# A change to a kernel

A Trainium2 kernel in raw Bass. Each change is traced through the code before it is run; then its result is given, and at the end why.

## The inputs

The reference program's inputs, by name, type and shape:

~~~text
x: float32 [64, 128, 256]
ctx_1024: float32 [64, 128, 256]
L0_xattn_Wq: float32 [256, 16]
L0_xattn_bq: float32 [16]
L0_xattn_Wout: float32 [256, 256]
L0_xattn_bout: float32 [256]
L0_ffn_w_gate: float32 [704, 256]
L0_ffn_w_up: float32 [704, 256]
L0_ffn_w_down: float32 [256, 704]
~~~

## The kernel

This version passes the check below. Parts that the changes do not touch are left out, as marked.

~~~python
from contextlib import ExitStack
import concourse.bass as bass
from concourse import mybir
ALU = mybir.AluOpType
ACT = mybir.ActivationFunctionType
AX = mybir.AxisListType
RMAX = bass.bass_isa.ReduceOp.max
F32 = mybir.dt.float32
F16 = mybir.dt.float16
BF16 = mybir.dt.bfloat16
U16 = mybir.dt.uint16
U32 = mybir.dt.uint32
P = 128
B, L, D = 64, 128, 256
DH = 16
HEADS = D // DH
FF = 704
K_TOP = 12
BLK = 16
NBX = D // BLK
NBH = FF // BLK
ROWS8 = L // HEADS
LN_EPS = 1e-5
KC = D // P
DCH = 2 * FF // P
LOCH = (FF + P - 1) // P
HALF = FF - (LOCH - 1) * P
UP = 1.0 + 2.0 ** -23
DOWN = 1.0 - 2.0 ** -23
SIXTH = UP / 6.0
TINY = 1e-12
# ... lines 32 to 34 left out
STICKY = 1.0 + 2.0 ** -9
GRID_SCALE, GRID_FLOOR = 512.0, 768.0
X_SCALE = 2.0 ** 11
W_TILES = 8
STEPS_A = B // W_TILES
UNITS = W_TILES // 2
GU_CH = 2 * FF // P
SEGS = [(256 * c, 256 * min(2, GU_CH - c)) for c in range(0, GU_CH, 2)] + [(256 * GU_CH + FF * j, FF) for j in range(2)]
WCOLS = 256 * GU_CH + 2 * FF
NP = B // 2
IH = BLK // 2
RUN_H, RUN_X = 2 * NBH, 2 * NBX
K_H, K_X, K_Q, K_S, K_W, K_R = 5, 3, 5, 2, 7, 3
FIRST, END = -6, NP + 3
N_PIECES = sum((n + RUN_H - 1) // P - n // P + 1 for n in range(0, 2 * FF, RUN_H))
def need(eng, sem, count):
    if not isinstance(count, int) or count > 0:
        eng.wait_ge(sem, count)
def high_half(ap):
    return ap.bitcast(U16).rearrange("p (n two) -> p n two", two=2)[:, :, 1]
def build(nc, x, ctx, wq, bq, wout, bout, w_gate, w_up, w_down, out):
    es = ExitStack()
    with es:
        def sb(name, shape, dt=F32):
            return es.enter_context(nc.sbuf_tensor(name, shape, dt))
        def sem(name):
            return es.enter_context(nc.semaphore(name))
        g_dram = nc.dram_tensor("g_scratch", [P, 2 * P], F32, kind="Internal").ap()
        w_dram = nc.dram_tensor("w_scratch", [P, 2 * P], F32, kind="Internal").ap()
        a_dram = nc.dram_tensor("a_scratch", [B * ROWS8, D], F32, kind="Internal").ap()
        xs = sb("xs", [P, B, D])
# ... lines 66 to 77 left out
        dT_hi = sb("dT_hi", [P, DCH, D], F16)
        dT_lo = sb("dT_lo", [P, LOCH, D], F16)
# ... lines 80 to 90 left out
        h_fac = sb("h_fac", [P, 1])
# ... lines 92 to 107 left out
        top = sb("top", [P, 2, 8])
# ... lines 109 to 115 left out
        s_bst = sb("s_bst", [P, 2, 2, 6])
        s_mv = sb("s_mv", [P, 2, 2, 2])
        s_ve = sb("s_ve", [P, 2, 2])
        s_r = sb("s_r", [P, 2, 2])
        s_nmr = sb("s_nmr", [P, 2, 2])
        x_bm = sb("x_bm", [P, 4, 2 * NBX])
        x_sh = sb("x_sh", [P, 2 * RUN_X], BF16)
        x_sl = sb("x_sl", [P, 2 * NBX], F16)
        h_bm = sb("h_bm", [P, 4, 2 * NBH])
        h_sh = sb("h_sh", [P, 2 * RUN_H], BF16)
        h_sl = sb("h_sl", [P, 2 * NBH], F16)
        hb = sb("hb", [P, 2 * FF])
        y_h = sb("y_h", [P, 2 * FF])
        h_t = sb("h_t", [P, 2 * FF], U16)
        h_c = sb("h_c", [P, 2 * FF], U16)
        x_t = sb("x_t", [P, 2 * D], U16)
        x_c = sb("x_c", [P, 2 * D], U16)
        sil = w_raw[:, 0:2 * FF].rearrange("p (a n) -> p a n", a=2)
        attn = w_raw[:, 2 * FF:2 * FF + 4 * D].rearrange("p (a n) -> p a n", a=2)
        xn = w_raw[:, 2 * FF + 4 * D:2 * FF + 6 * D]
        y_x = sb("y_x", [P, 2 * D])
# ... lines 137 to 141 left out
        ps = es.enter_context(nc.psum_tensor("ps", [P, 8, 512], F32))
        def bank(k):
            return ps[:, k, :]
        def bank16(k):
            return ps[:, k, :].bitcast(F16).rearrange("p (c n) -> p c n", n=P)
        s = {n: sem(n) for n in (
            "w_loaded", "small_loaded", "in_loaded0", "in_loaded1", "attn_loaded0", "attn_loaded1",
            "stored", "consts", "w_steps", "w_pool", "w_lo", "w_hi", "w_tr", "w_ev",
            "stats", "pool_a", "xn_a", "trx", "trc", "evx", "evc", "proj", "qk_ev", "qk_tr", "qkT_ev", "v_kept",
            "g_done", "g_ev", "g_io", "t_steps", "t_pe", "t_exp", "t_io", "a_io",
            "x1_done", "st_steps", "pool_st", "xn_ready", "x_steps", "x_sc", "x_sl", "x_trunc", "x4_steps", "lox",
            "h_steps", "h_sc", "h_sl", "h_trunc", "h4_steps", "loh", "o_done",
            "tb1", "tb2", "ev1", "ev2", "gate_done", "gu_done", "sil_done", "d_done")}
        in_loaded = [s["in_loaded0"], s["in_loaded1"]]
        attn_loaded = [s["attn_loaded0"], s["attn_loaded1"]]
        def pairs(eng, step, lo, hi, n0, n1):
            for i in range(lo, 2 * n0):
                step(i, i % 2)
            with eng.Fori(n0, n1) as n:
                step(n * 2, 0)
                step(n * 2 + 1, 1)
            for i in range(2 * n1, hi):
                step(i, i % 2)
        def on(i, lo, hi):
            return not isinstance(i, int) or lo <= i < hi
        def gu_out(i):
            p = i % 2
            return ps[:, 3 * p:3 * p + 3, :].rearrange("p k n -> p (k n)")
        def chunks_of(w, g):
            o, n = SEGS[g]
            r = RUN_H if n == FF else RUN_X
            return w[:, o:o + n].rearrange("p (c ih r) -> p c ih r", ih=IH, r=r)
        def runs_of(w, g):
            o, n = SEGS[g]
            r = RUN_H if n == FF else RUN_X
            return w[:, FF * (g % 2):FF * (g % 2) + n].rearrange("p (ih c r) -> p c ih r", ih=IH, r=r)
        def pair_ok(n):
            return 0 <= n < NP
        def tile_ok(i):
            return 0 <= i < B
        FILLS = []
        for part in range(2):
            for kc in range(KC):
                FILLS.append(("gu", part, kc, 0))
                FILLS.append(("gu", part, kc, 1))
        for part in range(2):
# ... lines 188 to 190 left out
        EARLY = 5
        def evacuate_weights(eng, fills):
            for f in fills:
                kind, part, a, b = FILLS[f]
                eng.wait_ge(s["w_tr"], f + 1)
                src = bank16(f % 4)
                if kind == "gu":
                    n0, n1 = (0, 8 * P) if b == 0 else (8 * P, 2 * FF)
                    last = eng.activation(guT[part][:, a, n0:n1], src.rearrange("p c n -> p (c n)")[:, 0:n1 - n0], ACT.Copy)
                else:
                    dst = (dT_hi if part == 0 else dT_lo)[:, a:a + b, :]
                    last = eng.activation(dst.rearrange("p c n -> p (c n)"),
                                          src.rearrange("p c n -> p (c n)")[:, 0:b * D], ACT.Copy)
                last.then_inc(s["w_ev"], 1)
        SEG_AT = {(0, 0): 0, (0, 2): 1, (1, 0): 2, (1, 2): 3, (6, 0): 4, (6, 2): 5, (7, 0): 6, (7, 1): 7}
        LOOP_A = (1, STEPS_A // 2)
        LOOP_B = (3, 29)
        block = es.enter_context(nc.Block())
        @block.sync
        def _(sp):
            def load(i, p):
                if on(i, 2, STEPS_A):
                    sp.wait_ge(s["trc"], (i - 1) * UNITS)
                sp.dma_start(xs[:, bass.ds(i * W_TILES, W_TILES), :],
                             x[bass.ds(i * W_TILES, W_TILES)].rearrange("b l d -> l b d")).then_inc(in_loaded[p], 16)
                sp.dma_start(ctx_sb[:, p], ctx[bass.ds(i * W_TILES, W_TILES)].rearrange("b l d -> l b d")
                             ).then_inc(in_loaded[p], 16)
            load(0, 0)
            for m, w in enumerate((w_gate, w_up)):
                for ih in range(IH):
                    n0 = m * FF + ih * RUN_H
                    at = n0
                    while at < n0 + RUN_H:
# ... lines 224 to 226 left out
                        src = bass.AP(w.tensor, row * D, [[BLK * D, n // 2], [D, 2], [1, D]])
                        sp.dma_start(w_raw[at - P * c:at - P * c + n, D * c:D * (c + 1)], src).then_inc(s["w_loaded"], 16)
                        at += n
            down_v = w_raw[:, 256 * GU_CH:WCOLS].rearrange("p (c n) -> p c n", n=FF)
# ... lines 231 to 252 left out
            def load_attn(n):
                if n >= 2:
                    sp.wait_ge(s["x1_done"], n - 1)
                for t in range(2):
                    row = (2 * n + t) * ROWS8 * D
                    sp.dma_start(attn[:, n % 2, t * D:(t + 1) * D], bass.AP(a_dram.tensor, row, [[0, HEADS], [D, ROWS8], [1, D]])
                                 ).then_inc(attn_loaded[n % 2], 16)
            def store(i):
                sp.wait_ge(s["o_done"], i + 1)
                sp.dma_start(out[i], xs[:, i, :]).then_inc(s["stored"], 16)
            for st in range(FIRST, END):
                if pair_ok(st + 6):
# ... lines 265 to 270 left out
        def _(pool):
            pool.memset(ident[:], 0.0).then_inc(s["consts"], 1)
            pool.memset(ones[:], 1.0).then_inc(s["consts"], 1)
            pool.memset(zeros[:], 0.0).then_inc(s["consts"], 1)
            pool.memset(neg_half[:], -0.5)
            pool.memset(neg_one[:], -1.0)
            pool.memset(eps_sb[:], LN_EPS).then_inc(s["consts"], 1)
            pool.wait_ge(s["consts"], 4)
            pool.affine_select(out=ident[:], in_=ident[:], compare_op=ALU.not_equal, fill=1.0, base=0,
                               pattern=[[-1, P]], channel_multiplier=1).then_inc(s["consts"], 1)
            pool.wait_ge(s["consts"], 5)
            pool.tensor_copy(ident16[:], ident[:]).then_inc(s["consts"], 1)
            def w_lo(g):
                pool.wait_ge(s["w_hi"], g + 1)
                pool.tensor_tensor(chunks_of(w_q[1], g), runs_of(hb, g), chunks_of(w_q[0], g), ALU.subtract
                                   ).then_inc(s["w_lo"], 1)
            def rstd(mv, ve, r, nmr, width, done, base):
                pool.tensor_tensor(nmr, mv[..., 0], neg_one[:, 0:width], ALU.mult)
                pool.tensor_tensor(ve, mv[..., 1], eps_sb[:, 0:width], ALU.add).then_inc(done, 1)
                pool.wait_ge(done, base + 1)
                pool.tensor_tensor(r, ve, neg_half[:, 0:width], ALU.pow).then_inc(done, 1)
                pool.wait_ge(done, base + 2)
                pool.tensor_tensor(nmr, nmr, r, ALU.mult).then_inc(done, 1)
            def step_a(i, p):
                pool.wait_ge(s["stats"], 2 * (i + 1))
                if on(i, 2, STEPS_A):
                    pool.wait_ge(s["xn_a"], UNITS * (i - 1))
                rstd(a_mv[:, p], a_ve[:, p], a_r[:, p], a_nmr[:, p], W_TILES, s["pool_a"], 3 * i)
            def keep_v(i, p):
                pool.wait_ge(s["qk_ev"], i + 1)
                pool.tensor_copy(v_all[:, bass.ds(i, 1), :], qk[:, p, 1:2, :]).then_inc(s["v_kept"], 1)
# ... lines 302 to 322 left out
            keep_v(STEPS_A - 1, 1)
            for st in range(FIRST, END):
                j, xa, a, b = st - 1, st + 2, st + 5, st + 4
                if pair_ok(xa):
                    pool.wait_ge(s["x_sc"], 2 * (xa + 1))
                    need(pool, s["lox"], xa)
                    pool.tensor_tensor(x_sl[:, :], x_bm[:, 3, :], x_sh[:, :].rearrange("p (b two) -> p b two", two=2)[:, :, 0],
                                       ALU.subtract).then_inc(s["x_sl"], 1)
                if pair_ok(j):
                    pool.wait_ge(s["h_sc"], 2 * (j + 1))
                    need(pool, s["loh"], j)
                    pool.tensor_tensor(h_sl[:, :], h_bm[:, 3, :], h_sh[:, :].rearrange("p (b two) -> p b two", two=2)[:, :, 0],
                                       ALU.subtract).then_inc(s["h_sl"], 1)
                    pool.wait_ge(s["h4_steps"], K_Q * (j + 1))
                    pool.wait_ge(s["h_sl"], j + 1)
                    need(pool, s["tb2"], 2 * st + 1 if j >= 2 else 0)
                    for t in range(2):
                        last = pool.tensor_tensor(
                            hq[:, j % 2, t, FF:2 * FF].rearrange("p (ih b il) -> p ih b il", ih=IH, il=2),
                            h_c[:, :].bitcast(F16).rearrange("p (ih t b il) -> p t ih b il", ih=IH, t=2, il=2)[:, t],
                            h_sl[:, t * NBH:(t + 1) * NBH].unsqueeze(1).unsqueeze(3).broadcast_to([P, IH, NBH, 2]), ALU.mult)
                    last.then_inc(s["loh"], 1)
                if pair_ok(xa):
                    pool.wait_ge(s["x4_steps"], K_Q * (xa + 1))
                    pool.wait_ge(s["x_sl"], xa + 1)
                    need(pool, s["tb2"], 2 * st + 2 if xa >= 2 else 0)
                    for t in range(2):
                        last = pool.tensor_tensor(
                            xq[:, xa % 2, t, 1, :].rearrange("p (ih b il) -> p ih b il", ih=IH, il=2),
                            x_c[:, :].bitcast(F16).rearrange("p (ih t b il) -> p t ih b il", ih=IH, t=2, il=2)[:, t],
                            x_sl[:, t * NBX:(t + 1) * NBX].unsqueeze(1).unsqueeze(3).broadcast_to([P, IH, NBX, 2]), ALU.mult)
                    last.then_inc(s["lox"], 1)
                if pair_ok(a):
                    pool.wait_ge(attn_loaded[a % 2], 32 * (a // 2 + 1))
                    x1 = xs[:, 2 * a:2 * a + 2, :].rearrange("p t n -> p (t n)")
                    pool.tensor_tensor(x1, x1, attn[:, a % 2, :], ALU.add).then_inc(s["x1_done"], 1)
                if pair_ok(b):
                    pool.wait_ge(s["st_steps"], K_S * (b + 1))
                    need(pool, s["xn_ready"], b - 1)
                    rstd(s_mv[:, b % 2], s_ve[:, b % 2], s_r[:, b % 2], s_nmr[:, b % 2], 2, s["pool_st"], b * K_R)
        @block.scalar
        def _(act):
            def w_hi(g):
                act.wait_ge(s["w_steps"], 7 + K_W * (g + 1))
                act.activation(chunks_of(w_q[0], g), runs_of(hb, g), ACT.Copy).then_inc(s["w_hi"], 1)
            def step_a(i, p):
                for u in range(UNITS):
# ... lines 370 to 382 left out
            def evac_x(m, p):
                act.wait_ge(s["trx"], m + 1)
                need(act, s["proj"], m - 1)
                act.activation(a_xT[:, p].rearrange("p c n -> p (c n)"), bank(p), ACT.Copy).then_inc(s["evx"], 1)
            pairs(act, step_a, 0, STEPS_A, LOOP_A[0], LOOP_A[1] - 1)
            evac_x(4 * STEPS_A - 1, 1)
            w_hi(len(SEGS) - 1)
            act.wait_ge(s["g_done"], STEPS_A)
            act.activation(g2[:, 0, :], bank(7)[:, 0:P], ACT.Copy).then_inc(s["g_ev"], 1)
            act.activation(g2[:, 1, :], bank(7)[:, 0:P], ACT.Copy).then_inc(s["g_ev"], 1)
            evacuate_weights(act, range(EARLY))
            act.wait_ge(s["t_steps"], 7)
            act.activation(wexp[:, 0, :], corr[:, 0, 0:P], ACT.Exp, bias=nmx[:, 0:1]).then_inc(s["t_exp"], 1)
            evacuate_weights(act, range(EARLY, len(FILLS)))
            act.preload_act_table(ACT.Silu)
            def scales(bm, sh, factor, done):
                act.activation(bm[:, 3, :], bm[:, 1, :], ACT.Copy, scale=factor).then_inc(done, 1)
                n = bm.shape[-1]
                act.activation(sh[:, :].rearrange("p (b two) -> p b two", two=2),
                               bm[:, 1, :].unsqueeze(2).broadcast_to([P, n, 2]), ACT.Copy, scale=factor).then_inc(done, 1)
            def split(t, c, y, done):
                top = high_half(y[:, :]).bitcast(BF16)
                act.activation(c[:, :].bitcast(BF16), top, ACT.Abs, scale=GRID_SCALE)
                act.activation(t[:, :].bitcast(F16), top, ACT.Copy, scale=STICKY).then_inc(done, 1)
            def ev1(i):
                act.wait_ge(s["tb1"], i - 3)
                act.activation(e1[:, :, :], bank16(6), ACT.Copy).then_inc(s["ev1"], 1)
            def ev2(i):
                c0, c1 = (0 if tile_ok(i - 4) else 3), (7 if tile_ok(i + 1) else 3)
                act.wait_ge(s["tb2"], i + 2)
                act.activation(e2[:, i % 2, c0:c1, :], bank16(6)[:, c0:c1, :], ACT.Copy).then_inc(s["ev2"], 1)
            def silu(i):
                act.wait_ge(s["gate_done"], i + 1)
                act.activation(sil[:, i % 2, :], gu_out(i)[:, 0:FF], ACT.Silu, scale=inv_gu[:, 0:1]).then_inc(s["sil_done"], 1)
            for st in range(FIRST, END):
                j, xa, xb = st - 1, st + 2, st + 3
                if pair_ok(xa):
                    act.wait_ge(s["x_steps"], K_X * xa + 2)
                    need(act, s["x4_steps"], K_Q * xa)
                    need(act, s["x_sl"], xa)
                    scales(x_bm, x_sh, X_SCALE * DOWN, s["x_sc"])
                if tile_ok(2 * st - 4):
                    ev1(2 * st)
                if pair_ok(j):
                    act.wait_ge(s["h_steps"], K_H * j + 4)
                    need(act, s["h4_steps"], K_Q * j)
                    need(act, s["h_sl"], j)
                    scales(h_bm, h_sh, h_fac[:, 0:1], s["h_sc"])
                if pair_ok(xa):
                    act.wait_ge(s["x4_steps"], K_Q * xa + 1)
                    need(act, s["lox"], xa)
                    split(x_t, x_c, y_x, s["x_trunc"])
                if tile_ok(2 * st - 4) or tile_ok(2 * st + 1):
                    ev2(2 * st)
                if pair_ok(j):
                    act.wait_ge(s["h4_steps"], K_Q * j + 1)
                    need(act, s["loh"], j)
                    split(h_t, h_c, y_h, s["h_trunc"])
                if tile_ok(2 * st):
                    silu(2 * st)
                if tile_ok(2 * st - 3):
                    ev1(2 * st + 1)
                if pair_ok(xb):
                    act.wait_ge(s["pool_st"], K_R * (xb + 1))
                    need(act, s["x4_steps"], K_Q * (xb - 1) + 1)
                    for t in range(2):
                        last = act.activation(xn[:, t * D:(t + 1) * D], xs[:, 2 * xb + t, :], ACT.Identity,
                                              scale=s_r[:, xb % 2, t:t + 1], bias=s_nmr[:, xb % 2, t:t + 1])
                    last.then_inc(s["xn_ready"], 1)
                if tile_ok(2 * st + 1):
                    silu(2 * st + 1)
# ... lines 454 to 456 left out
        def _(pe):
            pe.wait_ge(s["consts"], 6)
            pe.wait_ge(s["small_loaded"], 64)
            def project(m, p):
                u = p % UNITS
                for which, src, moved in ((0, a_xT, s["evx"]), (1, a_cT, s["evc"])):
                    pe.wait_ge(moved, m + 1)
                    for t in range(2):
                        col = which * P + (2 * u + t) * DH
                        for c in range(KC):
                            last = pe.matmul(bank(4 + p // UNITS)[:, col:col + DH], src[:, u % 2, 2 * t + c, :],
                                             wq_sb[:, c, :], start=(c == 0), stop=(c == KC - 1))
                last.then_inc(s["proj"], 1)
# ... lines 470 to 497 left out
            def transpose_qk(i, p):
                pe.wait_ge(s["qk_ev"], i + 1)
                for w in range(2):
                    last = pe.transpose(bank(6)[:, w * P:(w + 1) * P], qk[:, p, w, :], ident[:, :])
                last.then_inc(s["qk_tr"], 1)
            def add_g(i, first, final):
                pe.wait_ge(s["qkT_ev"], i + 1)
                pe.matmul(bank(7)[:, 0:P], qkT[:, 1, :], qkT[:, 0, :], start=first, stop=final).then_inc(s["g_done"], 1)
# ... lines 506 to 540 left out
            pe.wait_ge(s["qkT_ev"], STEPS_A)
            pe.matmul(bank(4)[:, 0:P], ones[:, :], dg[:, :], start=True, stop=True).then_inc(s["t_pe"], 1)
            for f in range(EARLY, len(FILLS)):
                transpose_weights(f)
# ... lines 545 to 556 left out
            def gu_bank(i, k):
                n0, n1 = 512 * k, min(512 * (k + 1), 2 * FF)
                dst = gu_out(i)[:, n0:n1]
                xt = e2[:, (i + 1) % 2, 3:7, :]
                for c in range(KC):
                    pe.matmul(dst, xt[:, c, :], guT[0][:, c, n0:n1], start=(c == 0), stop=False)
                    pe.matmul(dst, xt[:, c, :], guT[1][:, c, n0:n1], start=False, stop=False)
                    last = pe.matmul(dst, xt[:, KC + c, :], guT[0][:, c, n0:n1], start=False, stop=(c == KC - 1))
                return last
            def down(i):
# ... lines 567 to 570 left out
                for c in range(DCH):
                    if c == 8:
                        pe.wait_ge(s["ev2"], i + 2)
                    ht = e1[:, c, :] if c < 8 else e2[:, i % 2, c - 8, :]
                    last = pe.matmul(dst, ht, dT_hi[:, c, :], start=(c == 0), stop=(c == DCH - 1))
                    if c < LOCH - 1:
                        pe.matmul(dst, ht, dT_lo[:, c, :], start=False, stop=False)
                    elif c == LOCH - 1:
                        pe.matmul(dst, ht[0:HALF], dT_lo[0:HALF, c, :], start=False, stop=False)
                last.then_inc(s["d_done"], 1)
            pe.wait_ge(s["t_steps"], 16)
            pe.wait_ge(s["w_ev"], len(FILLS))
            for i in range(-1, B + 4):
                st, t, j, a = i // 2, i % 2, i - 4, i + 1
                if tile_ok(j):
                    pe.wait_ge(s["loh"], j // 2 + 1)
                    pe.wait_ge(s["h4_steps"], K_Q * (j // 2 + 1))
                    need(pe, s["ev2"], i + 1)
                    for k in range(8):
# ... lines 590 to 602 left out
                if tile_ok(a):
                    pe.wait_ge(s["lox"], a // 2 + 1)
                    pe.wait_ge(s["x4_steps"], K_Q * (a // 2 + 1))
                    for k in range(4):
                        last = pe.transpose(bank16(6)[:, 3 + k, :],
# ... lines 608 to 615 left out
        def _(dve):
            ws, n_gu = s["w_steps"], 256 * GU_CH // BLK
            def anchor(c):
                return dve.tensor_scalar(c.bitcast(BF16), c.bitcast(BF16), GRID_FLOOR, None, ALU.max)
            def offset(c, t):
                return dve.tensor_tensor(t.bitcast(F16), c.bitcast(BF16), t.bitcast(F16), ALU.subtract)
            def grid(c, t):
                return dve.tensor_tensor(c.bitcast(F16), c.bitcast(BF16), t.bitcast(F16), ALU.subtract)
# ... lines 624 to 667 left out
            def evac_qk(i, p):
                dve.wait_ge(s["proj"], UNITS * (i + 1))
                need(dve, s["v_kept"], i - 1)
                need(dve, s["qk_tr"], i - 1)
                dve.tensor_tensor(qk[:, p].rearrange("p w (t d) -> p (w t) d", d=DH),
                                  bank(4 + p)[:, 0:2 * P].rearrange("p (t d) -> p t d", d=DH),
                                  bq_bc[:, :].unsqueeze(1).broadcast_to([P, 2 * W_TILES, DH]), ALU.add
                                  ).then_inc(s["qk_ev"], 1)
            def evac_qkT(i):
                dve.wait_ge(s["qk_tr"], i + 1)
                need(dve, s["g_done"], i)
                dve.tensor_copy(qkT[:, :, :].rearrange("p w n -> p (w n)"), bank(6)[:, 0:2 * P]).then_inc(s["qkT_ev"], 1)
# ... lines 680 to 716 left out
            dve.tensor_scalar(h_tmp[:, 0:1], w_fac[:, 0:1], w_fac[:, 0:1], 2.0 ** (-5 - 26), ALU.mult, ALU.mult).then_inc(ws, 1)
            dve.tensor_scalar(h_tmp[:, 1:2], w_inv[:, 0:1], w_inv[:, 0:1], 2.0 ** (5 + 26), ALU.mult, ALU.mult).then_inc(ws, 1)
            dve.wait_ge(ws, wend + 2)
            dve.tensor_scalar(h_fac[:, 0:1], h_tmp[:, 0:1], DOWN, None, ALU.mult)
            dve.tensor_scalar(inv_out[:, :], w_inv[:, 1:2], h_tmp[:, 1:2], None, ALU.mult).then_inc(ws, 1)
            ts = s["t_steps"]
            big = 3.0e38
            dve.wait_ge(s["t_pe"], 1)
            dve.tensor_scalar(corr[:, 0, 0:P], bank(4)[:, 0:P], 1.0 / (B * DH), None, ALU.mult).then_inc(ts, 1)
            dve.memset(corr[:, 1, P:P + 4], big)
            dve.wait_ge(ts, 1)
            dve.max(top[:, 0, :], corr[:, 0, 0:P]).then_inc(ts, 1)
            dve.wait_ge(ts, 2)
            dve.match_replace(corr[:, 1, 0:P], top[:, 0, :], corr[:, 0, 0:P], -big).then_inc(ts, 1)
            dve.wait_ge(ts, 3)
            dve.max(top[:, 1, :], corr[:, 1, :]).then_inc(ts, 1)
            dve.wait_ge(ts, 4)
            dve.match_replace(corr[:, 2, :], top[:, 1, :], corr[:, 1, :], -big).then_inc(ts, 1)
            dve.wait_ge(ts, 5)
            dve.tensor_scalar(wexp[:, 1, :], corr[:, 2, 0:P], -big, None, ALU.is_equal).then_inc(ts, 1)
            dve.tensor_scalar(nmx[:, :], top[:, 0, 0:1], -1.0, None, ALU.mult).then_inc(ts, 1)
            dve.wait_ge(s["t_exp"], 1)
            dve.wait_ge(ts, 7)
            dve.tensor_tensor(wexp[:, 2, :], wexp[:, 0, :], wexp[:, 1, :], ALU.mult).then_inc(ts, 1)
            dve.wait_ge(ts, 8)
            dve.tensor_reduce(tsum[:, 0:1], wexp[:, 2, :], AX.X, ALU.add).then_inc(ts, 1)
            dve.wait_ge(ts, 9)
            dve.reciprocal(tsum[:, 1:2], tsum[:, 0:1]).then_inc(ts, 1)
            dve.wait_ge(ts, 10)
            dve.tensor_scalar(w2[:, 0, :], wexp[:, 2, :], tsum[:, 1:2], None, ALU.mult)
            dve.tensor_scalar(w2[:, 1, :], wexp[:, 2, :], tsum[:, 1:2], None, ALU.mult).then_inc(ts, 1)
            dve.wait_ge(s["t_pe"], 2)
            dve.tensor_copy(wp[:, :, :].rearrange("p h n -> p (h n)"), bank(5)).then_inc(ts, 1)
            for g in range(4):
                dve.wait_ge(s["t_pe"], 3 + g + (1 if g % 2 == 0 else 0))
                dve.tensor_tensor(a_sb[:, g, :], bank(6 + g // 2)[:, (g % 2) * D:(g % 2 + 1) * D], bout_bc[:, :],
                                  ALU.add).then_inc(ts, 1)
            hs, xst, h4, x4, stp = s["h_steps"], s["x_steps"], s["h4_steps"], s["x4_steps"], s["st_steps"]
            runs = "p (ih b il) -> p ih b il"
            def gate_up(i):
                dve.wait_ge(s["sil_done"], i + 1)
                dve.wait_ge(s["gu_done"], i + 1)
                h_v = hb[:, :].rearrange("p (ih t r) -> p t ih r", ih=IH, t=2)[:, i % 2]
                split = "p (ih r) -> p ih r"
                dve.scalar_tensor_tensor(out=h_v, in0=gu_out(i)[:, FF:2 * FF].rearrange(split, ih=IH), scalar=inv_gu[:, 0:1],
                                         in1=sil[:, i % 2, :].rearrange(split, ih=IH), op0=ALU.mult, op1=ALU.mult
                                         ).then_inc(hs, 1)
            def residual(i):
                dve.wait_ge(s["d_done"], i + 1)
                dve.scalar_tensor_tensor(out=xs[:, i, :], in0=bank(7)[:, (i % 2) * D:(i % 2 + 1) * D], scalar=inv_out[:, 0:1],
                                         in1=xs[:, i, :], op0=ALU.mult, op1=ALU.add).then_inc(s["o_done"], 1)
            for st in range(FIRST, END):
                j, xa, xb, b = st - 1, st + 2, st + 3, st + 4
                has_h, has_x, has_m, has_st = pair_ok(j), pair_ok(xa), pair_ok(xb), pair_ok(b)
                if has_h:
                    gate_up(2 * j + 1)
                    dve.wait_ge(hs, K_H * j + 2)
                    dve.tensor_reduce(h_bm[:, 0, :], hb[:, :].rearrange("p (ih b il) -> p b ih il", ih=IH, il=2), AX.XY,
                                      ALU.max, apply_absolute_value=True).then_inc(hs, 1)
                    dve.wait_ge(hs, K_H * j + 3)
                    need(dve, s["h_sc"], 2 * j)
                    dve.tensor_scalar(h_bm[:, 1, :], h_bm[:, 0, :], SIXTH, TINY, ALU.mult, ALU.max).then_inc(hs, 1)
                    dve.wait_ge(hs, K_H * j + 4)
                    dve.reciprocal(h_bm[:, 2, :], h_bm[:, 1, :]).then_inc(hs, 1)
                if has_x:
                    dve.wait_ge(xst, K_X * (xa + 1))
                    need(dve, s["x_trunc"], xa)
                    dve.tensor_tensor(y_x[:, :].rearrange(runs, ih=IH, il=2),
                                      xn.rearrange("p (b ih il) -> p ih b il", ih=IH, il=2),
                                      x_bm[:, 2, :].unsqueeze(1).unsqueeze(3).broadcast_to([P, IH, 2 * NBX, 2]), ALU.mult
                                      ).then_inc(x4, 1)
                if has_h:
                    dve.wait_ge(hs, K_H * (j + 1))
                    need(dve, s["h_trunc"], j)
                    dve.tensor_tensor(y_h[:, :].rearrange(runs, ih=IH, il=2), hb[:, :].rearrange(runs, ih=IH, il=2),
                                      h_bm[:, 2, :].unsqueeze(1).unsqueeze(3).broadcast_to([P, IH, 2 * NBH, 2]), ALU.mult
                                      ).then_inc(h4, 1)
                if has_x:
                    dve.wait_ge(s["x_trunc"], xa + 1)
                    anchor(x_c[:, :]).then_inc(x4, 1)
                if tile_ok(2 * st - 5):
                    residual(2 * st - 5)
                if has_x:
                    dve.wait_ge(x4, K_Q * xa + 2)
                    offset(x_c[:, :], x_t[:, :]).then_inc(x4, 1)
                    dve.wait_ge(x4, K_Q * xa + 3)
                    grid(x_c[:, :], x_t[:, :]).then_inc(x4, 1)
                    dve.wait_ge(x4, K_Q * xa + 4)
                    dve.wait_ge(s["x_sc"], 2 * (xa + 1))
                    need(dve, s["tb2"], 2 * st + 2 if xa >= 2 else 0)
                    dve.tensor_tensor(xq[:, xa % 2, :, 0, :].rearrange("p t (ih r) -> p ih t r", ih=IH),
                                      x_c[:, :].bitcast(F16).rearrange("p (ih t r) -> p ih t r", ih=IH, t=2),
                                      x_sh[:, :].rearrange("p (t r) -> p t r", t=2).unsqueeze(1).broadcast_to([P, IH, 2, RUN_X]),
                                      ALU.mult).then_inc(x4, 1)
                if has_h:
                    dve.wait_ge(s["h_trunc"], j + 1)
                    anchor(h_c[:, :]).then_inc(h4, 1)
                    dve.wait_ge(h4, K_Q * j + 2)
                    offset(h_c[:, :], h_t[:, :]).then_inc(h4, 1)
                if tile_ok(2 * st - 4):
                    residual(2 * st - 4)
                if has_h:
                    dve.wait_ge(h4, K_Q * j + 3)
                    grid(h_c[:, :], h_t[:, :]).then_inc(h4, 1)
                    dve.wait_ge(h4, K_Q * j + 4)
                    dve.wait_ge(s["h_sc"], 2 * (j + 1))
                    need(dve, s["tb2"], 2 * st + 1 if j >= 2 else 0)
                    dve.tensor_tensor(hq[:, j % 2, :, 0:FF].rearrange("p t (ih r) -> p ih t r", ih=IH),
                                      h_c[:, :].bitcast(F16).rearrange("p (ih t r) -> p ih t r", ih=IH, t=2),
                                      h_sh[:, :].rearrange("p (t r) -> p t r", t=2).unsqueeze(1).broadcast_to([P, IH, 2, RUN_H]),
                                      ALU.mult).then_inc(h4, 1)
                if tile_ok(2 * st):
                    gate_up(2 * st)
                if has_st:
                    dve.wait_ge(s["x1_done"], b + 1)
                    dve.nop(nofuse=True)
                    for t in range(2):
                        last = dve.bn_stats(s_bst[:, b % 2, t, :], xs[:, 2 * b + t, :])
                    last.then_inc(stp, 1)
                    dve.wait_ge(stp, K_S * b + 1)
                    need(dve, s["pool_st"], K_R * (b - 1))
                    dve.nop(nofuse=True)
                    for t in range(2):
                        last = dve.bn_aggr(s_mv[:, b % 2, t, :], s_bst[:, b % 2, t, :])
                    last.then_inc(stp, 1)
                if has_m:
                    dve.wait_ge(s["xn_ready"], xb + 1)
                    dve.tensor_reduce(x_bm[:, 0, :], xn.rearrange("p (b i) -> p b i", i=BLK), AX.X, ALU.max,
                                      apply_absolute_value=True).then_inc(xst, 1)
                    dve.wait_ge(xst, K_X * xb + 1)
                    need(dve, s["x_sc"], 2 * xb)
                    dve.tensor_scalar(x_bm[:, 1, :], x_bm[:, 0, :], SIXTH, TINY, ALU.mult, ALU.max).then_inc(xst, 1)
                    dve.wait_ge(xst, K_X * xb + 2)
                    dve.reciprocal(x_bm[:, 2, :], x_bm[:, 1, :]).then_inc(xst, 1)
_INS = ['x', 'ctx_1024', 'L0_xattn_Wq', 'L0_xattn_bq', 'L0_xattn_Wout', 'L0_xattn_bout', 'L0_ffn_w_gate',
        'L0_ffn_w_up', 'L0_ffn_w_down']
def kernel(**inputs):
    import numpy as _np
    import concourse.bacc as _bacc
    from concourse import mybir as _mybir
    from concourse.bass_utils import run_bass_kernel_spmd as _run
    nc = _bacc.Bacc("TRN2", target_bir_lowering=False, num_devices=1)
    arrays, args = {}, []
    for name in _INS:
        a = _np.ascontiguousarray(inputs[name])
        arrays[f"in_{name}_dram"] = a
        args.append(nc.dram_tensor(f"in_{name}_dram", a.shape, _mybir.dt.from_np(a.dtype), kind="ExternalInput").ap())
    args.append(nc.dram_tensor("out_0_dram", (B, L, D), _mybir.dt.float32, kind="ExternalOutput").ap())
    build(nc, *args)
    r = _run(nc, [arrays], core_ids=[0])
    return r.results[0]["out_0_dram"]
~~~

## The check

Each version is built for the chip and then run in the instruction-level simulator with its race detector on. The run must end, and the outputs must be finite and agree with the reference within bounds. A version can fail by a data race, a semaphore race, a deadlock, NaN or inf, wrong values, a read of memory that it has not written, or a refusal by the build. The simulator fills memory that was never written with NaN and refuses most reads of bytes that still belong to an earlier tile.

## Change 1, to the kernel above

~~~diff
--- before.py
+++ after.py
@@ -44,7 +44,9 @@
 NP = B // 2
 IH = BLK // 2
 RUN_H, RUN_X = 2 * NBH, 2 * NBX
-K_H, K_X, K_Q, K_S, K_W, K_R = 5, 3, 5, 2, 7, 3
+K_H, K_Q, K_S, K_W, K_R = 3, 5, 2, 7, 3
+NS = 2 * (NBH + NBX)
+SC0 = -2
 FIRST, END = -6, NP + 3
 N_PIECES = sum((n + RUN_H - 1) // P - n // P + 1 for n in range(0, 2 * FF, RUN_H))
 def need(eng, sem, count):
@@ -118,12 +120,11 @@
         s_ve = sb("s_ve", [P, 2, 2])
         s_r = sb("s_r", [P, 2, 2])
         s_nmr = sb("s_nmr", [P, 2, 2])
-        x_bm = sb("x_bm", [P, 4, 2 * NBX])
-        x_sh = sb("x_sh", [P, 2 * RUN_X], BF16)
-        x_sl = sb("x_sl", [P, 2 * NBX], F16)
-        h_bm = sb("h_bm", [P, 4, 2 * NBH])
-        h_sh = sb("h_sh", [P, 2 * RUN_H], BF16)
-        h_sl = sb("h_sl", [P, 2 * NBH], F16)
+        bm = sb("bm", [P, 4, NS])
+        sh = sb("sh", [P, 2 * NS], BF16)
+        sl = sb("sl", [P, NS], F16)
+        h_sh, x_sh = sh[:, 0:2 * RUN_H], sh[:, 2 * RUN_H:2 * NS]
+        h_sl, x_sl = sl[:, 0:RUN_H], sl[:, RUN_H:NS]
         hb = sb("hb", [P, 2 * FF])
         y_h = sb("y_h", [P, 2 * FF])
         h_t = sb("h_t", [P, 2 * FF], U16)
@@ -149,8 +150,8 @@
             "stored", "consts", "w_steps", "w_pool", "w_lo", "w_hi", "w_tr", "w_ev",
             "stats", "pool_a", "xn_a", "trx", "trc", "evx", "evc", "proj", "qk_ev", "qk_tr", "qkT_ev", "v_kept",
             "g_done", "g_ev", "g_io", "t_steps", "t_pe", "t_exp", "t_io", "a_io",
-            "x1_done", "st_steps", "pool_st", "xn_ready", "x_steps", "x_sc", "x_sl", "x_trunc", "x4_steps", "lox",
-            "h_steps", "h_sc", "h_sl", "h_trunc", "h4_steps", "loh", "o_done",
+            "x1_done", "st_steps", "pool_st", "xn_ready", "x_max", "x_sc", "sc_steps", "sl", "x_abs", "x_trunc", "x4_steps", "lox",
+            "h_steps", "h_sc", "h_abs", "h_trunc", "h4_steps", "loh", "o_done",
             "tb1", "tb2", "ev1", "ev2", "gate_done", "gu_done", "sil_done", "d_done")}
         in_loaded = [s["in_loaded0"], s["in_loaded1"]]
         attn_loaded = [s["attn_loaded0"], s["attn_loaded1"]]
@@ -179,6 +180,9 @@
             return 0 <= n < NP
         def tile_ok(i):
             return 0 <= i < B
+        def scaled(st):
+            h, x = pair_ok(st - 1), pair_ok(st + 2)
+            return (0 if h else RUN_H, NS if x else RUN_H) if h or x else None
         FILLS = []
         for part in range(2):
             for kc in range(KC):
@@ -198,9 +202,12 @@
                     n0, n1 = (0, 8 * P) if b == 0 else (8 * P, 2 * FF)
                     last = eng.activation(guT[part][:, a, n0:n1], src.rearrange("p c n -> p (c n)")[:, 0:n1 - n0], ACT.Copy)
                 else:
-                    dst = (dT_hi if part == 0 else dT_lo)[:, a:a + b, :]
-                    last = eng.activation(dst.rearrange("p c n -> p (c n)"),
-                                          src.rearrange("p c n -> p (c n)")[:, 0:b * D], ACT.Copy)
+                    flat = src.rearrange("p c n -> p (c n)")
+                    whole = b - 1 if part == 1 and a + b == LOCH else b
+                    dst = (dT_hi if part == 0 else dT_lo)[:, a:a + b, :].rearrange("p c n -> p (c n)")
+                    if whole < b:
+                        eng.activation(dst[0:HALF, whole * D:b * D], flat[0:HALF, whole * D:b * D], ACT.Copy)
+                    last = eng.activation(dst[:, 0:whole * D], flat[:, 0:whole * D], ACT.Copy)
                 last.then_inc(s["w_ev"], 1)
         SEG_AT = {(0, 0): 0, (0, 2): 1, (1, 0): 2, (1, 2): 3, (6, 0): 4, (6, 2): 5, (7, 0): 6, (7, 1): 7}
         LOOP_A = (1, STEPS_A // 2)
@@ -274,6 +281,7 @@
             pool.memset(zeros[:], 0.0).then_inc(s["consts"], 1)
             pool.memset(neg_half[:], -0.5)
             pool.memset(neg_one[:], -1.0)
+            pool.memset(dT_lo[:, LOCH - 1, :], 0.0)
             pool.memset(eps_sb[:], LN_EPS).then_inc(s["consts"], 1)
             pool.wait_ge(s["consts"], 4)
             pool.affine_select(out=ident[:], in_=ident[:], compare_op=ALU.not_equal, fill=1.0, base=0,
@@ -323,18 +331,18 @@
             keep_v(STEPS_A - 1, 1)
             for st in range(FIRST, END):
                 j, xa, a, b = st - 1, st + 2, st + 5, st + 4
-                if pair_ok(xa):
-                    pool.wait_ge(s["x_sc"], 2 * (xa + 1))
-                    need(pool, s["lox"], xa)
-                    pool.tensor_tensor(x_sl[:, :], x_bm[:, 3, :], x_sh[:, :].rearrange("p (b two) -> p b two", two=2)[:, :, 0],
-                                       ALU.subtract).then_inc(s["x_sl"], 1)
+                if scaled(st):
+                    n0, n1 = scaled(st)
+                    need(pool, s["h_sc"], 2 * min(j + 1, NP))
+                    need(pool, s["x_sc"], 2 * min(xa + 1, NP))
+                    need(pool, s["loh"], j)
+                    need(pool, s["lox"], min(xa, NP))
+                    pool.tensor_tensor(sl[:, n0:n1], bm[:, 3, n0:n1],
+                                       sh[:, 2 * n0:2 * n1].rearrange("p (b two) -> p b two", two=2)[:, :, 0],
+                                       ALU.subtract).then_inc(s["sl"], 1)
                 if pair_ok(j):
-                    pool.wait_ge(s["h_sc"], 2 * (j + 1))
-                    need(pool, s["loh"], j)
-                    pool.tensor_tensor(h_sl[:, :], h_bm[:, 3, :], h_sh[:, :].rearrange("p (b two) -> p b two", two=2)[:, :, 0],
-                                       ALU.subtract).then_inc(s["h_sl"], 1)
                     pool.wait_ge(s["h4_steps"], K_Q * (j + 1))
-                    pool.wait_ge(s["h_sl"], j + 1)
+                    pool.wait_ge(s["sl"], st - SC0 + 1)
                     need(pool, s["tb2"], 2 * st + 1 if j >= 2 else 0)
                     for t in range(2):
                         last = pool.tensor_tensor(
@@ -344,7 +352,7 @@
                     last.then_inc(s["loh"], 1)
                 if pair_ok(xa):
                     pool.wait_ge(s["x4_steps"], K_Q * (xa + 1))
-                    pool.wait_ge(s["x_sl"], xa + 1)
+                    pool.wait_ge(s["sl"], st - SC0 + 1)
                     need(pool, s["tb2"], 2 * st + 2 if xa >= 2 else 0)
                     for t in range(2):
                         last = pool.tensor_tensor(
@@ -395,14 +403,14 @@
             act.activation(wexp[:, 0, :], corr[:, 0, 0:P], ACT.Exp, bias=nmx[:, 0:1]).then_inc(s["t_exp"], 1)
             evacuate_weights(act, range(EARLY, len(FILLS)))
             act.preload_act_table(ACT.Silu)
-            def scales(bm, sh, factor, done):
-                act.activation(bm[:, 3, :], bm[:, 1, :], ACT.Copy, scale=factor).then_inc(done, 1)
-                n = bm.shape[-1]
-                act.activation(sh[:, :].rearrange("p (b two) -> p b two", two=2),
-                               bm[:, 1, :].unsqueeze(2).broadcast_to([P, n, 2]), ACT.Copy, scale=factor).then_inc(done, 1)
-            def split(t, c, y, done):
+            def scales(n0, n1, factor, done):
+                act.activation(bm[:, 3, n0:n1], bm[:, 1, n0:n1], ACT.Copy, scale=factor).then_inc(done, 1)
+                act.activation(sh[:, 2 * n0:2 * n1].rearrange("p (b two) -> p b two", two=2),
+                               bm[:, 1, n0:n1].unsqueeze(2).broadcast_to([P, n1 - n0, 2]), ACT.Copy, scale=factor
+                               ).then_inc(done, 1)
+            def split(t, c, y, abs_done, done):
                 top = high_half(y[:, :]).bitcast(BF16)
-                act.activation(c[:, :].bitcast(BF16), top, ACT.Abs, scale=GRID_SCALE)
+                act.activation(c[:, :].bitcast(BF16), top, ACT.Abs, scale=GRID_SCALE).then_inc(abs_done, 1)
                 act.activation(t[:, :].bitcast(F16), top, ACT.Copy, scale=STICKY).then_inc(done, 1)
             def ev1(i):
                 act.wait_ge(s["tb1"], i - 3)
@@ -416,28 +424,26 @@
                 act.activation(sil[:, i % 2, :], gu_out(i)[:, 0:FF], ACT.Silu, scale=inv_gu[:, 0:1]).then_inc(s["sil_done"], 1)
             for st in range(FIRST, END):
                 j, xa, xb = st - 1, st + 2, st + 3
-                if pair_ok(xa):
-                    act.wait_ge(s["x_steps"], K_X * xa + 2)
-                    need(act, s["x4_steps"], K_Q * xa)
-                    need(act, s["x_sl"], xa)
-                    scales(x_bm, x_sh, X_SCALE * DOWN, s["x_sc"])
                 if tile_ok(2 * st - 4):
                     ev1(2 * st)
+                if scaled(st):
+                    act.wait_ge(s["sc_steps"], 2 * (st - SC0) + 1)
+                    need(act, s["sl"], st - SC0)
                 if pair_ok(j):
-                    act.wait_ge(s["h_steps"], K_H * j + 4)
                     need(act, s["h4_steps"], K_Q * j)
-                    need(act, s["h_sl"], j)
-                    scales(h_bm, h_sh, h_fac[:, 0:1], s["h_sc"])
+                    scales(0, RUN_H, h_fac[:, 0:1], s["h_sc"])
                 if pair_ok(xa):
+                    need(act, s["x4_steps"], K_Q * xa)
+                    scales(RUN_H, NS, X_SCALE * DOWN, s["x_sc"])
                     act.wait_ge(s["x4_steps"], K_Q * xa + 1)
                     need(act, s["lox"], xa)
-                    split(x_t, x_c, y_x, s["x_trunc"])
+                    split(x_t, x_c, y_x, s["x_abs"], s["x_trunc"])
                 if tile_ok(2 * st - 4) or tile_ok(2 * st + 1):
                     ev2(2 * st)
                 if pair_ok(j):
                     act.wait_ge(s["h4_steps"], K_Q * j + 1)
                     need(act, s["loh"], j)
-                    split(h_t, h_c, y_h, s["h_trunc"])
+                    split(h_t, h_c, y_h, s["h_abs"], s["h_trunc"])
                 if tile_ok(2 * st):
                     silu(2 * st)
                 if tile_ok(2 * st - 3):
@@ -573,10 +579,8 @@
                         pe.wait_ge(s["ev2"], i + 2)
                     ht = e1[:, c, :] if c < 8 else e2[:, i % 2, c - 8, :]
                     last = pe.matmul(dst, ht, dT_hi[:, c, :], start=(c == 0), stop=(c == DCH - 1))
-                    if c < LOCH - 1:
+                    if c < LOCH:
                         pe.matmul(dst, ht, dT_lo[:, c, :], start=False, stop=False)
-                    elif c == LOCH - 1:
-                        pe.matmul(dst, ht[0:HALF], dT_lo[0:HALF, c, :], start=False, stop=False)
                 last.then_inc(s["d_done"], 1)
             pe.wait_ge(s["t_steps"], 16)
             pe.wait_ge(s["w_ev"], len(FILLS))
@@ -751,7 +755,7 @@
                 dve.wait_ge(s["t_pe"], 3 + g + (1 if g % 2 == 0 else 0))
                 dve.tensor_tensor(a_sb[:, g, :], bank(6 + g // 2)[:, (g % 2) * D:(g % 2 + 1) * D], bout_bc[:, :],
                                   ALU.add).then_inc(ts, 1)
-            hs, xst, h4, x4, stp = s["h_steps"], s["x_steps"], s["h4_steps"], s["x4_steps"], s["st_steps"]
+            hs, sc, h4, x4, stp = s["h_steps"], s["sc_steps"], s["h4_steps"], s["x4_steps"], s["st_steps"]
             runs = "p (ih b il) -> p ih b il"
             def gate_up(i):
                 dve.wait_ge(s["sil_done"], i + 1)
@@ -766,37 +770,45 @@
                 dve.scalar_tensor_tensor(out=xs[:, i, :], in0=bank(7)[:, (i % 2) * D:(i % 2 + 1) * D], scalar=inv_out[:, 0:1],
                                          in1=xs[:, i, :], op0=ALU.mult, op1=ALU.add).then_inc(s["o_done"], 1)
             for st in range(FIRST, END):
-                j, xa, xb, b = st - 1, st + 2, st + 3, st + 4
-                has_h, has_x, has_m, has_st = pair_ok(j), pair_ok(xa), pair_ok(xb), pair_ok(b)
+                j, xa, b = st - 1, st + 2, st + 4
+                has_h, has_x, has_st = pair_ok(j), pair_ok(xa), pair_ok(b)
                 if has_h:
                     gate_up(2 * j + 1)
+                if tile_ok(2 * st - 5):
+                    residual(2 * st - 5)
+                if has_h:
                     dve.wait_ge(hs, K_H * j + 2)
-                    dve.tensor_reduce(h_bm[:, 0, :], hb[:, :].rearrange("p (ih b il) -> p b ih il", ih=IH, il=2), AX.XY,
+                    dve.tensor_reduce(bm[:, 0, 0:RUN_H], hb[:, :].rearrange("p (ih b il) -> p b ih il", ih=IH, il=2), AX.XY,
                                       ALU.max, apply_absolute_value=True).then_inc(hs, 1)
-                    dve.wait_ge(hs, K_H * j + 3)
+                if has_x:
+                    dve.wait_ge(s["xn_ready"], xa + 1)
+                    dve.tensor_reduce(bm[:, 0, RUN_H:NS], xn.rearrange("p (b i) -> p b i", i=BLK), AX.X, ALU.max,
+                                      apply_absolute_value=True).then_inc(s["x_max"], 1)
+                if scaled(st):
+                    n0, n1 = scaled(st)
+                    need(dve, hs, K_H * min(j + 1, NP))
+                    need(dve, s["x_max"], min(xa + 1, NP))
                     need(dve, s["h_sc"], 2 * j)
-                    dve.tensor_scalar(h_bm[:, 1, :], h_bm[:, 0, :], SIXTH, TINY, ALU.mult, ALU.max).then_inc(hs, 1)
-                    dve.wait_ge(hs, K_H * j + 4)
-                    dve.reciprocal(h_bm[:, 2, :], h_bm[:, 1, :]).then_inc(hs, 1)
+                    need(dve, s["x_sc"], 2 * min(xa, NP))
+                    dve.tensor_scalar(bm[:, 1, n0:n1], bm[:, 0, n0:n1], SIXTH, TINY, ALU.mult, ALU.max).then_inc(sc, 1)
+                    dve.wait_ge(sc, 2 * (st - SC0) + 1)
+                    dve.reciprocal(bm[:, 2, n0:n1], bm[:, 1, n0:n1]).then_inc(sc, 1)
+                    dve.wait_ge(sc, 2 * (st - SC0) + 2)
                 if has_x:
-                    dve.wait_ge(xst, K_X * (xa + 1))
                     need(dve, s["x_trunc"], xa)
                     dve.tensor_tensor(y_x[:, :].rearrange(runs, ih=IH, il=2),
                                       xn.rearrange("p (b ih il) -> p ih b il", ih=IH, il=2),
-                                      x_bm[:, 2, :].unsqueeze(1).unsqueeze(3).broadcast_to([P, IH, 2 * NBX, 2]), ALU.mult
+                                      bm[:, 2, RUN_H:NS].unsqueeze(1).unsqueeze(3).broadcast_to([P, IH, 2 * NBX, 2]), ALU.mult
                                       ).then_inc(x4, 1)
                 if has_h:
-                    dve.wait_ge(hs, K_H * (j + 1))
                     need(dve, s["h_trunc"], j)
                     dve.tensor_tensor(y_h[:, :].rearrange(runs, ih=IH, il=2), hb[:, :].rearrange(runs, ih=IH, il=2),
-                                      h_bm[:, 2, :].unsqueeze(1).unsqueeze(3).broadcast_to([P, IH, 2 * NBH, 2]), ALU.mult
+                                      bm[:, 2, 0:RUN_H].unsqueeze(1).unsqueeze(3).broadcast_to([P, IH, 2 * NBH, 2]), ALU.mult
                                       ).then_inc(h4, 1)
                 if has_x:
+                    dve.wait_ge(s["x_abs"], xa + 1)
+                    anchor(x_c[:, :]).then_inc(x4, 1)
                     dve.wait_ge(s["x_trunc"], xa + 1)
-                    anchor(x_c[:, :]).then_inc(x4, 1)
-                if tile_ok(2 * st - 5):
-                    residual(2 * st - 5)
-                if has_x:
                     dve.wait_ge(x4, K_Q * xa + 2)
                     offset(x_c[:, :], x_t[:, :]).then_inc(x4, 1)
                     dve.wait_ge(x4, K_Q * xa + 3)
@@ -806,16 +818,23 @@
                     need(dve, s["tb2"], 2 * st + 2 if xa >= 2 else 0)
                     dve.tensor_tensor(xq[:, xa % 2, :, 0, :].rearrange("p t (ih r) -> p ih t r", ih=IH),
                                       x_c[:, :].bitcast(F16).rearrange("p (ih t r) -> p ih t r", ih=IH, t=2),
-                                      x_sh[:, :].rearrange("p (t r) -> p t r", t=2).unsqueeze(1).broadcast_to([P, IH, 2, RUN_X]),
+                                      x_sh.rearrange("p (t r) -> p t r", t=2).unsqueeze(1).broadcast_to([P, IH, 2, RUN_X]),
                                       ALU.mult).then_inc(x4, 1)
+                if has_st:
+                    dve.wait_ge(s["x1_done"], b + 1)
+                    dve.nop(nofuse=True)
+                    for t in range(2):
+                        last = dve.bn_stats(s_bst[:, b % 2, t, :], xs[:, 2 * b + t, :])
+                    last.then_inc(stp, 1)
                 if has_h:
-                    dve.wait_ge(s["h_trunc"], j + 1)
+                    dve.wait_ge(s["h_abs"], j + 1)
                     anchor(h_c[:, :]).then_inc(h4, 1)
-                    dve.wait_ge(h4, K_Q * j + 2)
-                    offset(h_c[:, :], h_t[:, :]).then_inc(h4, 1)
                 if tile_ok(2 * st - 4):
                     residual(2 * st - 4)
                 if has_h:
+                    dve.wait_ge(s["h_trunc"], j + 1)
+                    dve.wait_ge(h4, K_Q * j + 2)
+                    offset(h_c[:, :], h_t[:, :]).then_inc(h4, 1)
                     dve.wait_ge(h4, K_Q * j + 3)
                     grid(h_c[:, :], h_t[:, :]).then_inc(h4, 1)
                     dve.wait_ge(h4, K_Q * j + 4)
@@ -823,31 +842,17 @@
                     need(dve, s["tb2"], 2 * st + 1 if j >= 2 else 0)
                     dve.tensor_tensor(hq[:, j % 2, :, 0:FF].rearrange("p t (ih r) -> p ih t r", ih=IH),
                                       h_c[:, :].bitcast(F16).rearrange("p (ih t r) -> p ih t r", ih=IH, t=2),
-                                      h_sh[:, :].rearrange("p (t r) -> p t r", t=2).unsqueeze(1).broadcast_to([P, IH, 2, RUN_H]),
+                                      h_sh.rearrange("p (t r) -> p t r", t=2).unsqueeze(1).broadcast_to([P, IH, 2, RUN_H]),
                                       ALU.mult).then_inc(h4, 1)
                 if tile_ok(2 * st):
                     gate_up(2 * st)
                 if has_st:
-                    dve.wait_ge(s["x1_done"], b + 1)
-                    dve.nop(nofuse=True)
-                    for t in range(2):
-                        last = dve.bn_stats(s_bst[:, b % 2, t, :], xs[:, 2 * b + t, :])
-                    last.then_inc(stp, 1)
                     dve.wait_ge(stp, K_S * b + 1)
                     need(dve, s["pool_st"], K_R * (b - 1))
                     dve.nop(nofuse=True)
                     for t in range(2):
                         last = dve.bn_aggr(s_mv[:, b % 2, t, :], s_bst[:, b % 2, t, :])
                     last.then_inc(stp, 1)
-                if has_m:
-                    dve.wait_ge(s["xn_ready"], xb + 1)
-                    dve.tensor_reduce(x_bm[:, 0, :], xn.rearrange("p (b i) -> p b i", i=BLK), AX.X, ALU.max,
-                                      apply_absolute_value=True).then_inc(xst, 1)
-                    dve.wait_ge(xst, K_X * xb + 1)
-                    need(dve, s["x_sc"], 2 * xb)
-                    dve.tensor_scalar(x_bm[:, 1, :], x_bm[:, 0, :], SIXTH, TINY, ALU.mult, ALU.max).then_inc(xst, 1)
-                    dve.wait_ge(xst, K_X * xb + 2)
-                    dve.reciprocal(x_bm[:, 2, :], x_bm[:, 1, :]).then_inc(xst, 1)
 _INS = ['x', 'ctx_1024', 'L0_xattn_Wq', 'L0_xattn_bq', 'L0_xattn_Wout', 'L0_xattn_bout', 'L0_ffn_w_gate',
         'L0_ffn_w_up', 'L0_ffn_w_down']
 def kernel(**inputs):
~~~

### Trace

1. The diff, hunk by hunk.
- Constants: `K_H` 5 to 3, `K_X` gone, `NS = 120`, `SC0 = -2`.
- Buffers: `x_bm`/`h_bm`, `x_sh`/`h_sh`, `x_sl`/`h_sl` become `bm`, `sh`, `sl`, with views.
- Semaphores: `x_steps`, `x_sl`, `h_sl` go; `x_max`, `sc_steps`, `sl`, `x_abs`, `h_abs` come.
- `scaled(st)`: a column range.
- Weight evacuation: the last `dT_lo` chunk is written on 64 partitions only.
- Pool: memset of `dT_lo[:, 5, :]`; one subtraction into `sl`.
- ACT: `ev1(2*st)` first, then h scales, x scales, x split; Abs gets its own increment.
- PE: the K=64 matmul becomes K=128.
- DVE: x maxima move one stage later, h and x share scale and reciprocal, `residual(2*st-5)` and `bn_stats` move earlier, anchors wait on Abs only.

2. Views. `NBH=44`, `NBX=16`, `RUN_H=88`, `RUN_X=32`. `h_sh` is 0:176 = 2*88 and `x_sh` is 176:240 = 2*32. `h_sl` is 0:88, `x_sl` 88:120. The Pool products slice `h_sl[:, t*44:...]` and `x_sl[:, t*16:...]`, inside their views. `bm` holds 4*120 floats, the sum of the old two. All starts are element-aligned. Semaphores grow by two. No printed line still names `K_X`, `x_steps` or an old buffer.

3. Stage numbering. `j=st-1` is valid for st 1..32, `xa=st+2` for st -2..29. `scaled` is therefore a tuple at every st from -2 to 32 without a gap: (88,120) for -2..0, (0,120) for 1..29, (0,88) for 30..32. `sc_steps` gains 2 per stage, so entering stage st it is 2*(st+2). ACT's wait `2*(st - SC0) + 1` is 1 at -2, 7 at 1, 69 at 32. `sl` gains 1, and `st - SC0 + 1` is 1, 4, 35. The counts match.

4. `h_steps`. `gate_up(2j)` ends stage j (3j+1), `gate_up(2j+1)` opens stage j+1 (3j+2), then the reduction (3j+3). `dve.wait_ge(hs, K_H * j + 2)` needs both halves; at j=0 that is 2, at j=31 it is 95. `need(dve, hs, K_H * min(j + 1, NP))` then gives 3 and 96. Any left-out wait of the form `K_H*j+1` or `+2` keeps its meaning; others cannot be judged.

5. Does the shared scale overwrite live data? `bm[:, 0]` was last read by the previous `tensor_scalar`, which the DVE waited for through `sc`. `bm[:, 1]` is read by the reciprocal (waited at `2*(st - SC0) + 2`) and by ACT: `need(h_sc, 2*j)` and `need(x_sc, 2*min(xa, NP))`. At st=30 the latter is 64, exactly the total. `bm[:, 2]` is read by the `y_x` and `y_h` products; ACT waits for each before Abs, and the DVE waits `x_abs`/`h_abs`, so both ended before the next stage. This closes.

6. `bm[:, 3]` and `sh`. ACT waits `need(s["sl"], st - SC0)`, so Pool's previous subtraction is done. DVE readers of `sh` are held by `h4_steps K_Q*j` for h and `x4_steps K_Q*xa` for x, each before its own `scales`. Pool's subtraction waits both `h_sc` and `x_sc` with clamped counts (st=1: 2 and 8; st=32: 64 and 64). Its write to `sl` waits `loh j` and `lox min(xa, NP)`, the old readers. Closed.

7. `xn` is single. ACT writes pair xb at stage xb-3 after `x4_steps K_Q*(xb-1)+1`. The delayed maximum now reads xn in stage xa-2. Could ACT overwrite it first? The maximum increments `x_max`, the DVE waits on it before the scale, and `y_x` follows; so `x4` at +1 implies both reads finished. The first maximum, st=-2, waits `xn_ready` 1, given by ACT at st=-3. Closed by ACT's wait on `x4_steps` at `K_Q*(xb-1)+1`.

8. Abs split. `anchor` alters `x_c` while ACT may still copy `y_x` into `x_t`; those are other bytes. `offset` waits `x_trunc xa+1` and `x4 K_Q*xa+2`. `y_x` is rewritten only after `x_trunc xa`. The h side reads the same, with `h_trunc` before `offset`. ACT's next write of `x_c` waits `x4 K_Q*xa+1` and `lox xa`, past all readers.

9. Could moved waits close a cycle? Stage st, middle trip st=10.
- ACT `ev1(20)` waits `tb1` 17, for tile 16, pair 8: `loh` 9 and `h4` 45, both of stage 9. Nothing of DVE stage 10 is needed.
- DVE `gate_up(19)` and `residual(15)` need PE iteration 19, with `silu(19)` and ev2(19) from ACT stage 9. `down` is partly left out; its printed wait at c=8 is `ev2` 21, the copy of iteration 19.
- ACT then waits `sc_steps`, whose DVE predecessors also need `xn_ready` 13 (ACT stage 9).
- DVE `xq` waits `tb2` 22, PE iteration 20, whose bank 6 must be emptied by `ev1(20)`; ACT has placed that before its `sc_steps` wait.
- `ev2(20)` follows the x split, which needs only `y_x` and `lox` 12 of stage 9. `residual(16)` then has its `down`.
- `bn_stats` waits `x1_done` 15 for pair 14, added by Pool in stage 9 after products whose inputs are stage 9.
Every edge points backwards. At st=-4, pair 0 was added by Pool at st=-5. No cycle in the printed lines.

10. Split `bn_stats`/`bn_aggr`. `stp` becomes 2b+1, then the wait `K_S*b+1` precedes the aggregation. `s_bst` slot b%2 was last read by `bn_aggr` b-2, covered by the wait in b-1. `s_mv` keeps its `pool_st` guard.

11. The K=128 matmul. `LOCH=6`, `HALF=64`. Partitions 64..127 of `dT_lo` chunk 5 now meet columns 704..767 of `hq`, the h remainders. These are finite, already multiplied with `dT_hi[:, 5, :]`. Are the 64 lower rows zero? Pool memsets them before `eps_sb`, whose increment is `consts` 4, and PE waits `consts` 6 before any transpose. ACT writes only `0:HALF` there, after `w_tr`. Each Q7 core runs its instructions in turn and an instruction completes when all eight are done, as the Trainium skill's "GPSIMD Engine Reference" says, so `consts` covers the earlier memset. The product adds zero, so values are unchanged.

12. Evacuation slices. The fill sizes for down weights are left out. A bank holds 1024 fp16, so b is at most 4; six chunks as 4+2 would give `whole=1`, with two nonempty copies. Only b=1 would make an empty one, and the printed lines do not show it. The first copy lacks an increment, but `w_ev` hangs on the later copy, and ScalarE is strict FIFO. PE's accumulation flags are unchanged: `start` only at `dT_hi` c=0.

13. Weighing. No fault was found in the printed code. The riskiest new access is the shared `bm[:, 1, n0:n1]` write against ACT's reads, closed by `need(dve, s["x_sc"], 2 * min(xa, NP))` and its h counterpart. The remaining risk lies in left-out PE waits and in the fill sizes. The forecast is a pass.

Verdict before the run: it passes the check (chance of passing: 88 in 100).

### Result

The version passed the check. It also gave the right result on a Trainium2 chip.

## Why change 1 passed

A near version failed with a data race:

~~~text
RaceCondition: Serialization hazard (Pool instruction with Q7 core 4 writing SBUF partitions 64-79 then Pool instruction with Q7 core 0 writing SBUF partitions 64-79): the earlier instruction is Pool instruction #9 and engine Pool is only synchronized with Pool instructions through #4 when the current instruction issues; two Q7 cores both reading, or both writing, the same 16 SBUF partitions at the same time can corrupt data and hang the Pool engine (seen on trn2 hardware). Make the Pool engine wait for the earlier instruction's completion before it issues the current one.
Earlier instruction:
I-374 :  PL Memset out=[dt.float32@neg_one_set:[[8, 128], [1, 8]]] mode=Const constant=3212836864 
[cut]
~~~

From that version to this one:

~~~diff
--- before.py
+++ after.py
@@ -282,5 +282,5 @@
             pool.memset(neg_half[:], -0.5)
             pool.memset(neg_one[:], -1.0)
-            pool.memset(dT_lo[HALF:P, LOCH - 1, :], 0.0)
+            pool.memset(dT_lo[:, LOCH - 1, :], 0.0)
             pool.memset(eps_sb[:], LN_EPS).then_inc(s["consts"], 1)
             pool.wait_ge(s["consts"], 4)
~~~

The change adds `pool.memset(dT_lo[:, LOCH - 1, :], 0.0)` so that the widened matmul finds zeros on partitions 64 to 127 of chunk 5. ACT now fills only `0:HALF` there.

The easiest place to break is the start partition of that memset. It stands directly after `pool.memset(neg_one[:], -1.0)`, with no Pool wait until `pool.wait_ge(s["consts"], 4)`. By the settled rule, Q7 cores count from the operand's start partition, so a start of 0 gives partitions 64-79 to core 4. The neighbouring memsets also start at 0, and each core runs its own share in turn.

The near version wrote `dT_lo[HALF:P, LOCH - 1, :]`, start 64, which gives partitions 64-79 to core 0. The message names core 4 writing them in Pool instruction #9, printed as the `neg_one` Memset, and then core 0, with Pool synchronized only through #4. The later instruction is cut off, but the two versions differ only in this memset's start, and only a start of 64 gives partitions 64-79 to core 0, so it is this memset. The message supplies the rule: two Q7 cores both writing the same 16 partitions need a completion wait between the instructions.

Visibility also holds. The `eps_sb` memset follows and supplies the fourth `consts` increment, and `pe.wait_ge(s["consts"], 6)` precedes PE's transposes. ACT's write follows `w_tr`, and its `0:HALF` copy leaves the upper zeros alone.

The trace in hindsight. The forecast was right. Step 11 comes nearest. It shows that the zeros are in place before use, but never asks which Q7 core serves partitions 64-79 or whether the start partition agrees with the unwaited memset before it. That risk held only through the start of 0. Step 13 accordingly leaves it out of both its riskiest access and its remaining risk.

The recounts agree: `sc_steps` 1, 7, 69; `sl` 1, 4, 35; `h_steps` 95 and 96; `tb2` 22 at stage 10.

Step 9 leaned on left-out PE and ACT lines, and step 12 guessed the 4+2 fills. The simulator pass settles deadlock and empty copies for the simulated run. The chip result separately shows one correct run.

To carry over. When a change adds a Pool compute instruction on a partial partition range, compare its start partition with those of the unwaited Pool instructions around it: a start of 64 after a start of 0 on all 128 partitions, both writing or both reading, puts two Q7 cores on the same 16 partitions.
